# Batched latent cross-attention with rotary positions, then a tile-routed spline feed-forward layer

A Trainium2 kernel in raw Bass, and a series of changes to it. Each change is traced through the code, then its result is given.

Each engine has its own instruction stream, and counting semaphores are the only order between streams. Per batch, Vector and Pool normalise the token tiles in `xs`, the Tensor engine transposes them and ScalarE copies the result into `xT`, and projections, turned probabilities, `attend` and `out_proj` pass through PSUM banks whose `full` and `free` counters are addressed by position functions such as `pos_oc` and `pos_av`. Many operands are split into a high and a low part, the high written by ScalarE and the low by Vector or Pool. `out_proj` results are added into `acc`, which SP stores to the output, and the feed-forward of one batch runs inside the heads of the next, the last batch's in a tail, on parts of `xT` named `fy`, `fx`, `fs` and `fsel`, with `s_f` counting Vector steps and `s_fpool` counting three Pool steps per tile. At the end a scatter with accumulate adds the spline result to the output.

## The inputs

The reference program's inputs, by name, type and shape:

~~~text
x: float32 [8, 512, 1024]
ctx_2048: float32 [8, 512, 1024]
itok_BxS_0_1023: int32 [8, 512]
L0_xattn_W_kvc: float32 [1024, 256]
L0_xattn_W_dq: float32 [1024, 384]
L0_xattn_W_uq: float32 [384, 2048]
L0_xattn_W_qr: float32 [384, 1024]
L0_xattn_W_uk: float32 [256, 2048]
L0_xattn_W_kr: float32 [256, 64]
L0_xattn_W_uv: float32 [256, 2048]
L0_xattn_W_o: float32 [2048, 1024]
L0_ffn_ln_gamma: float32 [1024]
L0_ffn_ln_beta: float32 [1024]
L0_ffn_spline_bases: float32 [64, 16, 16]
L0_ffn_spline_slopes: float32 [64, 16, 16]
L0_ffn_output_scale: float32 [64]
~~~

## The kernel

This version passes the check below. Parts that the changes do not touch are left out, as marked.

~~~python
from contextlib import ExitStack
import concourse.bass as bass
from concourse import mybir
F32 = mybir.dt.float32
F32R = mybir.dt.float32r
BF16 = mybir.dt.bfloat16
I32 = mybir.dt.int32
U32 = mybir.dt.uint32
ALU = mybir.AluOpType
ACT = mybir.ActivationFunctionType
AX = mybir.AxisListType
P = 128
HALF = 512
LOOKBACK = 8
NEG = -1.0e30
BIG = 3.0e38
LN_EPS = 1e-5
ROUND = 8388608.0
GRID = 16
SLICE = 16
NT = 64
CLUSTERS = 8
def xattn_ffn_kernel(nc, x, ctx_in, seg, w_kvc, w_dq, w_uq, w_qr, w_uk, w_kr, w_uv, w_o,
                     gamma, beta, bases, slopes, oscale, cos_t, sin_t, out):
    B, T, D = x.shape
    KVC, QC = w_kvc.shape[1], w_dq.shape[1]
    R = w_kr.shape[1]
    HR = R // 2
    H = w_uq.shape[1] // P
    TT = T // P
    DB = D // P
    CB, QB = KVC // P, QC // P
    HQ = 4
    NQ = H // HQ
    SCALE = 1.0 / float(P + R) ** 0.5
    NTOK = B * T // P
# ... lines 37 to 39 left out
    CQ, DQ = 10, 14
    PAIRS = H // 2
    AN, BN, CN, DN = A0 + NQ * AQ, B0 + NQ * BQ, NQ * CQ, NQ * DQ
# ... lines 43 to 51 left out
    def pos_c(b, q, k):
        return b * CN + q * CQ + k
    def pos_d(b, q, k):
        return b * DN + q * DQ + k
    def pos_av(b, q, i):
        return pos_d(b, q, 2 + 6 * (i // 2) + i % 2)
    def pos_oc(b, q, pair, w):
        return pos_c(b, q, 2 + 4 * pair + w // 2)
    def pos_od(b, q, pair, w):
        return pos_d(b, q, 4 + 6 * pair + w // 2)
    def pos_t(b, q, i, qt):
        return b * TN + T0 + 2 * ((q * HQ + i) * TT + qt)
# ... lines 64 to 69 left out
    NF = 25
    NL = 5
    with ExitStack() as ctx:
        def sb(name, shape, dt=F32):
            return ctx.enter_context(nc.sbuf_tensor(name, shape, dt))
        def bank(name, dt=F32):
            return ctx.enter_context(nc.psum_tensor(name, [P, HALF], dt))
        def sem(name):
            return ctx.enter_context(nc.semaphore(name))
# ... lines 79 to 87 left out
        WO = [sb("w_o_pair_hi", [P, 2, D], F32R), sb("w_o_pair_lo", [P, 2, D], F32R)]
# ... lines 89 to 101 left out
        V = [sb("values_hi", [P, TT, HQ * P], F32R), sb("values_lo", [P, TT, HQ * P], F32R)]
        qh, ql = sb("q_hi", [P, T], F32R), sb("q_lo", [P, T], F32R)
        kh, kl = sb("k_hi", [P, T], F32R), sb("k_lo", [P, T], F32R)
        E = sb("exps_ring", [P, 2, T])
        Ph = [sb("probs_hi", [P, 2, T], F32R), sb("probs_lo", [P, 2, T], F32R)]
        PT = [sb("probsT_hi", [P, TT, T], F32R), sb("probsT_lo", [P, TT, T], F32R)]
# ... lines 108 to 123 left out
        mv = sb("ln_mean_var", [P, 4])
        st2 = sb("ffn_stats", [P, 2, 6])
        mv2 = sb("ffn_mean_var", [P, 8])
        gb = sb("gamma_b", [P, D])
        bb = sb("beta_b", [P, D])
        ssb = sb("slope_sign_b", [P, D], BF16)
        sl = xT[:, 0, 0:256]
        tie = sb("tie_order", [P, NT])
        ts = sb("tile_scores", [P, NT])
        cs = sb("cluster_scores", [P, CLUSTERS])
        key = sb("tile_key", [P, NT])
        kmax = sb("key_max", [P, 1])
        oh = sb("onehot", [P, NT], BF16)
# ... lines 137 to 140 left out
        fy = xT[:, 0:2, :].rearrange("p a n -> p (a n)")
        fx = xT[:, 2:4, :].rearrange("p a n -> p (a n)")
        fs = xT[:, 4:6, :].rearrange("p a n -> p (a n)")
        fsel = xT[:, 6:8, :].rearrange("p a n -> p (a n)")
        tmi = xT[:, 7, 0:T].bitcast(I32)
        idt = xT[:, 6, 0:P]
        wkr = xT[:, 5, 0:CB * R].rearrange("p (c r) -> p c r", c=CB)
        ssf = xT[:, 2:4, :].rearrange("p a n -> p (a n)")
        sgn64 = xT[:, 1, 0:SLICE]
        ssum = xT[:, 1, SLICE:2 * SLICE]
        AFTER[:] = [sem("waits_apart")]
        s_const = sem("constants_in")
        s_wkr = sem("w_kr_in_sem")
        s_sl = sem("slopes_in")
        s_iota = sem("ramps")
        s_setup = sem("setup_pool")
# ... lines 157 to 207 left out
        oh_dram = nc.dram_tensor("onehot_scratch", [NTOK, P, NT], BF16).ap()
        ss_dram = nc.dram_tensor("slope_sign_scratch", [NT, SLICE], F32).ap()
# ... lines 210 to 237 left out
        def _(sp):
            def load_dq(b):
                if not (isinstance(b, int) and b == 0):
                    wait_apart(sp, fullA, (b - 1) * AN + 4)
                    wait_apart(sp, fullB, (b - 1) * BN + 3)
                sp.dma_start(wD[:, :, :], wdq_v).then_inc(s_wd, 16)
# ... lines 244 to 247 left out
            def load_xs(b, j):
                if j >= 2:
                    wait_apart(sp, fullT, b * TN + 2 * (j - 2) + 2)
                elif not (isinstance(b, int) and b == 0):
                    wait_apart(sp, s_wolo, 2 * PAIRS * b - 1 + j)
                src = x_t[b, j] if j < TT else c_t[b, j - TT]
                sp.dma_start(xs[:, j % 2, :], src).then_inc(s_xs[j % 2], 16)
# ... lines 255 to 258 left out
            def load_qr(q):
                sp.dma_start(wqr[:, :, :], wqr_v[:, :, bass.ds(q * HQ * R, HQ * R)]).then_inc(s_wqr, 16)
            def load_uv(q):
                sp.dma_start(wuv[:, :, :], wuv_v[:, :, bass.ds(q * HQ * P, HQ * P)]).then_inc(s_wuv, 16)
# ... lines 263 to 283 left out
            def into(b, q, nxt):
# ... lines 285 to 292 left out
                if not (isinstance(b, int) and b == 0):
                    if not isinstance(q, int):
                        wait_apart(sp, s_f, ((b - 1) * TT + q) * NF)
                    wait_apart(sp, s_x1, 16 * TT * b)
                    sp.dma_start(fsel, o_t[b - 1, q] if isinstance(q, int) else
                                 o_t[b - 1, bass.ds(q, 1)].rearrange("a p d -> (a p) d")).then_inc(s_x1in, 16)
                stack_head(b, q, HQ - 1)
            def heads(b, q, nxt, q0):
                for i in range(HQ - 1):
# ... lines 302 to 307 left out
                    if i == 0:
                        load_o(b, q, 0)
                        wait_apart(sp, fullC, pos_c(b, q, 2))
                        wait_apart(sp, fullD, pos_d(b, q, 2))
                        load_uv(nxt)
                load_o(b, q, 1)
            sp.dma_start(wkr, wkr_v).then_inc(s_wkr, 16)
            sp.dma_start(cosT[:, :], cos_t).then_inc(s_const, 16)
            sp.dma_start(sinT[:, :], sin_t).then_inc(s_const, 16)
            load_xs(0, 0)
            load_xs(0, 1)
            load_dq(0)
            load_xs(0, 2)
            load_xs(0, 3)
            load_qr(0)
            for h in range(2):
                load_uq(h, h)
                load_uk(h, h)
            load_uv(0)
            load_xs(0, 4)
            load_xs(0, 5)
            load_kvc(0)
            load_xs(0, 6)
            load_xs(0, 7)
            sp.dma_start(gb[:, :], gamma.rearrange("(a n) -> a n", a=1).broadcast_to([P, D])).then_inc(s_const, 16)
            sp.dma_start(bb[:, :], beta.rearrange("(a n) -> a n", a=1).broadcast_to([P, D])).then_inc(s_const, 16)
            for t in range(TT):
                sp.dma_start(acc[:, t, :], x_t[0, t]).then_inc(s_acc, 16)
            into(0, 0, 1)
            def ffn_stores(b, q):
                k = b * TT + q
                tile = bass.ds(q, 1)
                wait_apart(sp, s_fpool, k * 3 + 1)
                sp.dma_start(o_t[b, tile].rearrange("a p d -> (a p) d"), fy).then_inc(s_z, 16)
                wait_apart(sp, s_f, k * NF + 17)
                sp.dma_start(oh_dram[bass.ds(k, 1)].rearrange("a p t -> (a p) t"), oh[:, :]).then_inc(s_oh, 16)
            def body(b, first, last):
                if not last:
                    load_dq(b + 1)
# ... lines 347 to 354 left out
                if not last:
# ... lines 356 to 360 left out
                    for t in range(TT):
                        wait_apart(sp, freeC, pos_oc(b, NQ - 1, 1, 2 * t) + 1)
                        wait_apart(sp, freeD, pos_od(b, NQ - 1, 1, 2 * t + 1) + 1)
                        sp.dma_start(o_t[b, t], acc[:, t, :]).then_inc(s_x1, 16)
                    into(b + 1, 0, 1)
                    wait_apart(sp, s_x1, 16 * TT * (b + 1))
# ... lines 367 to 384 left out
        def _(pool):
            n_set = [0]
            def setup(ins):
                n_set[0] += 1
                ins.then_inc(s_setup, 1)
                wait_apart(pool, s_setup, n_set[0])
            setup(pool.memset(idt, 0.0))
            setup(pool.affine_select(out=idt, in_=idt, compare_op=ALU.not_equal, fill=1.0,
# ... lines 393 to 397 left out
            setup(pool.iota(tmi[:, 0:NT], [[-512, CLUSTERS], [-1, NT // CLUSTERS]],
                            base=512 * (CLUSTERS - 1) + 8 * SLICE + NT // CLUSTERS - 1, channel_multiplier=0))
            setup(pool.tensor_copy(tie[:, :], tmi[:, 0:NT]))
            setup(pool.memset(run[:, 0, :], BIG))
            setup(pool.memset(run[:, 1, :], -BIG))
            setup(pool.memset(nhalf[:, :], -0.5))
            pool.dma_start(sl[0:NT, :], slopes.rearrange("t j g -> t (j g)")).then_inc(s_sl, 16)
            wait_apart(pool, s_seta, 1)
            pool.dma_start(ss_dram, sgn64[0:NT, :]).then_inc(s_ssd, 16)
            wait_apart(pool, s_ssd, 16)
            pool.dma_start(ssf, ss_dram.rearrange("(a t) j -> a (t j)", a=1).broadcast_to([P, D]))\
                .then_inc(s_ssb, 16)
            wait_apart(pool, s_ssb, 16)
            setup(pool.tensor_copy(ssb[:, :], ssf))
            def masks(b, first):
                if not first:
                    wait_apart(pool, s_sm, b * H * TT)
                    for i in range(HQ):
                        wait_apart(pool, s_stack[i], 64 * b * NQ)
                pool.dma_start(segi[:, :], seg_v[b], allow_slow_non_contiguous=True).then_inc(s_seg, 16)
                wait_apart(pool, s_seg, 16 * (b + 1))
                c = Chain(pool, s_mask, b * NM)
                c.do(pool.tensor_copy(segf[:, 0, :], segi[:, :]))
                c.do(pool.tensor_scalar(segf[:, 1, :], segf[:, 0, :], -float(LOOKBACK), None, ALU.add))
                for t in range(TT):
                    lo, hi = mtmp[:, 0, :], mtmp[:, 1, :]
                    c.do(pool.tensor_scalar(lo, kidx[:, :], segf[:, 1, t:t + 1], None, ALU.is_ge))
                    c.do(pool.tensor_scalar(hi, kidx[:, :], segf[:, 0, t:t + 1], None, ALU.is_le))
                    c.do(pool.tensor_tensor(lo, lo, hi, ALU.mult))
                    c.do(pool.tensor_scalar(mask[:, t, :], lo, 1.0, -NEG, ALU.subtract, ALU.mult))
                assert c.n == NM
            def rstds(b):
                for t in range(TT):
                    wait_apart(pool, s_ln, (b * TT + t) * NL + 4)
                    pool.tensor_tensor(mv[:, 3:4], mv[:, 2:3], nhalf[:, :], ALU.pow).then_inc(s_rstd, 1)
            def rope_lo(b, k):
                wait_apart(pool, s_rhi, rope_no(b, k) + 1)
                pool.tensor_tensor(rl[:, :, :], rr[:, :, :], rh[:, :, :].bitcast(F32), ALU.subtract)\
                    .then_inc(s_rlo, 1)
# ... lines 437 to 446 left out
            def ffn_norms(b, t, x1):
                k = b * TT + t
                base = k * NF
                wait_apart(pool, s_f, base + 4)
                pool.tensor_tensor(mv2[:, 3:4], mv2[:, 2:3], nhalf[:, :], ALU.pow).then_inc(s_rstd2, 1)
                wait_apart(pool, s_f, base + 9)
                pool.tensor_tensor(mv2[:, 7:8], mv2[:, 6:7], nhalf[:, :], ALU.pow).then_inc(s_rstd2, 1)
                wait_apart(pool, s_f, base + 10)
                pool.tensor_tensor(fy, fy, x1, ALU.add).then_inc(s_fpool, 1)
                wait_apart(pool, s_sign, k + 1)
                pool.tensor_tensor(fs, fs, ssb[:, :], ALU.mult).then_inc(s_fpool, 1)
            def ffn_select(b, t):
                base = (b * TT + t) * NF
                wait_apart(pool, s_f, base + 17)
                pool.tensor_tensor(fsel.rearrange("p (t j) -> p t j", j=SLICE),
                                   fx.rearrange("p (t j) -> p t j", j=SLICE),
                                   onehot_wide(), ALU.mult).then_inc(s_fpool, 1)
            def sort_qr(n):
                wait_apart(pool, s_wqr, 16 * (n + 1))
                for c in range(QB):
                    for j in range(2):
                        ins = pool.tensor_copy(
                            wqp[:, c, j, :].rearrange("p (h r) -> p h r", r=HR),
                            wqr[:, c, :].rearrange("p (h j r) -> p j h r", j=2, r=HR)[:, j])
                ins.then_inc(s_sorted, 1)
            rstds(0)
            sort_qr(0)
            masks(0, True)
            rope_lo(0, 0)
            k_rope_lo(0)
            sort_qr(1)
            def body(b, first, last):
                def quad(q):
                    if not first:
# ... lines 481 to 498 left out
            for t in range(TT):
                ffn_norms(B - 1, t, acc[:, t, :])
                ffn_select(B - 1, t)
            wait_apart(pool, fullD, B * DN)
            wait_apart(pool, fullC, B * CN)
            wait_apart(pool, fullA, B * AN)
            wait_apart(pool, fullB, B * BN)
# ... lines 506 to 514 left out
            for k in range(NTOK):
                if k % 8 == 0:
                    wait_apart(pool, s_gv, NG0 + (k // 8 + 1) * NGG)
                pool.indirect_dma_start(rows, bass.IndirectOffsetOnAxis(ap=idxi[:, k:k + 1], axis=0),
                                        fd[:, k, :], None, compute_op=ALU.add).then_inc(s_sc, 16)
            wait_apart(pool, s_sc, 16 * NTOK)
        @block.scalar
        def _(act):
            act.wait_ge(s_setv, 1)
            act.activation(sgn64[0:NT, :], ssum[0:NT, :], ACT.Sign).then_inc(s_seta, 1)
            def stage_turned(b, j, ctx_side):
                for half in range(2):
                    k = (TT * 2 if ctx_side else 0) + 2 * j + half
                    act.wait_ge(fullT, b * TN + k + 1)
                    if k == 0 and not (isinstance(b, int) and b <= 1):
                        act.wait_ge(s_f, (b - 1) * TT * NF)
                        act.wait_ge(s_fpool, (b - 1) * TT * 3)
                        act.wait_ge(s_z, 16 * (b - 1) * TT)
                    if k == 0 and isinstance(b, int) and b == 0:
                        act.wait_ge(s_setup, 11)
                        act.wait_ge(s_setup, 12)
                        act.wait_ge(s_ssd, 16)
                        act.wait_ge(s_setv, 7)
                    act.activation(xT[:, 4 * half:4 * half + 4, j * P:(j + 1) * P],
                                   psT[k % 2][:, :].rearrange("p (c n) -> p c n", c=4), ACT.Copy)\
                       .then_inc(freeT, 1)
            def down(ps, full, free, n, dst):
                act.wait_ge(full, n + 1)
                act.activation(dst, ps[:, :], ACT.Copy).then_inc(free, 1)
# ... lines 544 to 549 left out
            def values(b, q, kts=range(TT)):
                for kt in kts:
                    ps, full, free, n = ((psC, fullC, freeC, pos_c(b, q, kt // 2)) if kt % 2 == 0 else
                                         (psD, fullD, freeD, pos_d(b, q, kt // 2)))
                    act.wait_ge(full, n + 1)
                    act.activation(V[0][:, kt, :], ps[:, :], ACT.Copy).then_inc(s_vhi, 1)
            def k_rope_hi(b):
                act.wait_ge(s_rope, b * NR + 5)
# ... lines 558 to 564 left out
            def expo(b, q, i, qt):
                act.wait_ge(s_sm, tile_no(b, q, i, qt) + 1)
                act.activation(E[:, qt % 2, :], E[:, qt % 2, :], ACT.Exp, scale=-1.0,
                               bias=mx[:, i % 2, qt:qt + 1],
                               accum_out=rs[:, i % 2, qt:qt + 1]).then_inc(s_exp, 1)
            def probs_hi(b, q, i, qt, very_first):
                n = tile_no(b, q, i, qt)
                act.wait_ge(s_rinv, n + 1)
                if not very_first:
                    if qt < 2 and isinstance(q, int) and q == 0 and i == 0:
                        act.wait_ge(fullT, b * TN - 4 + 2 * qt + 2)
                    else:
                        act.wait_ge(fullT, pos_t(b, q, i, qt) - 2)
                act.activation(Ph[0][:, qt % 2, :], E[:, qt % 2, :], ACT.Copy,
                               scale=ri[:, i % 2, qt:qt + 1]).then_inc(s_prob, 1)
            def probs_turned(b, q, i, qt):
                for part in range(2):
                    act.wait_ge(fullT, pos_t(b, q, i, qt) + part + 1)
                    act.activation(PT[part][:, :, qt * P:(qt + 1) * P],
                                   psT[part][:, :].rearrange("p (c n) -> p c n", c=TT), ACT.Copy)\
                       .then_inc(freeT, 1)
            def attended(b, q, i):
                act.wait_ge(fullD, pos_av(b, q, i) + 1)
                act.activation(attn[0][:, i % 2, :], psD[:, :], ACT.Copy).then_inc(s_ahi, 1)
            def wo_hi(b, q, pair, j, very_first):
                n = (b * NQ + q) * 2 + pair
                act.wait_ge(s_wo[j], 16 * (n + 1))
                if not very_first:
                    act.wait_ge(fullC, pos_oc(b, q, 0, 8) if pair else pos_oc(b, q - 1, 1, 8))
                    act.wait_ge(fullD, pos_od(b, q, 0, 8) if pair else pos_od(b, q - 1, 1, 8))
                act.activation(WO[0][:, j, :], xs[:, j, :], ACT.Copy).then_inc(s_wohi, 1)
            def sign(b, t):
                act.wait_ge(s_f, (b * TT + t) * NF + 11)
                act.activation(fs, fx, ACT.Sign).then_inc(s_sign, 1)
            def prologue(b, first):
                for j in range(TT):
                    stage_turned(b, j, False)
                down(psA, fullA, freeA, b * AN, qc[:, 0, :])
                down(psB, fullB, freeB, b * BN, qc[:, 1, :])
                down(psA, fullA, freeA, b * AN + 1, qc[:, 2, :])
                stage_turned(b, 0, True)
                stage_turned(b, 1, True)
                stage_turned(b, 2, True)
                stage_turned(b, 3, True)
                rope_hi(b, 0, not first)
                down(psB, fullB, freeB, b * BN + 2, kvc[:, 0, :])
                down(psA, fullA, freeA, b * AN + 3, kvc[:, 1, :])
                k_rope_hi(b)
                q_hi(b, 0, 0)
                k_hi(b, 0, 0)
            prologue(0, True)
            def body(b, first, last):
                def head(q, i, q0, nxt=None):
                    vf = first and q0 and i == 0
                    if nxt is not None:
                        rope_hi(b, nxt, True)
                    split_early = i == HQ - 1 and nxt is None
                    if split_early:
                        wo_hi(b, q, 1, 0, False)
                        wo_hi(b, q, 1, 1, False)
                    expo(b, q, i, 0)
                    expo(b, q, i, 1)
                    probs_hi(b, q, i, 0, vf)
                    probs_hi(b, q, i, 1, vf)
                    if i > 0:
                        attended(b, q, i - 1)
                    elif not q0:
                        attended(b, q - 1, HQ - 1)
                    else:
                        values(b, 0, [1])
                    probs_turned(b, q, i, 0)
                    if i % 2 == 1 and not split_early:
                        wo_hi(b, q, i // 2, 0, first and q0 and i == 1)
                    expo(b, q, i, 2)
                    probs_hi(b, q, i, 2, False)
                    if q0 and i == 0:
                        values(b, 0, [2])
                    probs_turned(b, q, i, 1)
                    expo(b, q, i, 3)
                    if nxt is not None:
                        q_hi(b, nxt, 0)
                    elif i < HQ - 1:
                        q_hi(b, q, i + 1)
                    probs_hi(b, q, i, 3, False)
                    if q0 and i == 0:
                        values(b, 0, [3])
                    probs_turned(b, q, i, 2)
                    if nxt is not None:
                        k_hi(b, nxt, 0)
                    elif i < HQ - 1:
                        k_hi(b, q, i + 1)
                    probs_turned(b, q, i, 3)
                    if i % 2 == 1 and not split_early:
                        wo_hi(b, q, i // 2, 1, first and q0 and i == 1)
                    if i == 0 and not q0:
                        values(b, q)
                    if i == 0 and not first:
                        sign(b - 1, q)
# ... lines 663 to 677 left out
            for g in range(NTOK // 4):
                act.wait_ge(s_g, 2 + g + 1)
                act.activation(ohT[:, g * 512:(g + 1) * 512], psTb[g % 2][0:NT, 0:512], ACT.Copy)\
                   .then_inc(s_ge, 1)
        @block.vector
        def _(dve):
            dve.wait_ge(s_sl, 16)
            dve.tensor_reduce(ssum[0:NT, :], sl[0:NT, :].rearrange("p (j g) -> p j g", g=GRID), AX.X, ALU.add)\
               .then_inc(s_setv, 1)
            dve.wait_ge(s_wkr, 16)
            for c in range(2):
                dve.tensor_copy(wkra[:, :, c, :], wkr).then_inc(s_setv, 1)
                dve.tensor_scalar(wkrb[:, :, c, 0:HR], wkr[:, :, HR:R], -1.0, None, ALU.mult).then_inc(s_setv, 1)
                dve.tensor_copy(wkrb[:, :, c, HR:R], wkr[:, :, 0:HR]).then_inc(s_setv, 1)
            def norm_stats(b, t):
                xt = xs[:, t % 2, :]
                dve.wait_ge(s_xs[t % 2], 16 * (b * TT + t // 2 + 1))
                if not (isinstance(b, int) and b == 0 and t == 0):
                    dve.wait_ge(s_ln, (b * TT + t) * NL)
                c = Chain(dve, s_ln, (b * TT + t) * NL)
                for h in range(2):
                    c.do(dve.bn_stats(st[:, h, :], xt[:, h * HALF:(h + 1) * HALF]), wait=h == 1)
                c.do(dve.bn_aggr(mv[:, 0:2], st[:, :, :].rearrange("p a s -> p (a s)")))
                c.do(dve.tensor_scalar(mv[:, 2:3], mv[:, 1:2], LN_EPS, None, ALU.add), wait=False)
            def norm_x(b, t):
                xt = xs[:, t % 2, :]
                dve.wait_ge(s_rstd, b * TT + t + 1)
                dve.tensor_scalar(xt, xt, mv[:, 0:1], mv[:, 3:4], ALU.subtract, ALU.mult).then_inc(s_ln, 1)
            def rope_k(b):
                dve.wait_ge(s_rope, b * NR + 4)
                dve.wait_ge(s_rhi, b * (NQ + 1) + 1)
                dve.wait_ge(s_rlo, b * (NQ + 1) + 1)
                dve.wait_ge(fullA, b * AN + 5)
                dve.tensor_tensor(rt[:, 0, :], psA[:, :], cosT[:, :], ALU.mult).then_inc(freeA, 1)
                dve.wait_ge(fullB, b * BN + 4)
                dve.tensor_tensor(rt[:, 1, :], psB[:, :], sinT[:, :], ALU.mult).then_inc(freeB, 1)
                dve.wait_ge(freeA, b * AN + 5)
                dve.wait_ge(freeB, b * BN + 4)
                dve.tensor_tensor(rr[:, 0, :], rt[:, 0, :], rt[:, 1, :], ALU.add).then_inc(s_rope, 1)
            def rope_q(b, q):
                n = rope_no(b, q)
# ... lines 719 to 742 left out
            def values_lo(b, q, kts=range(TT)):
                for kt in kts:
                    ps, free = (psC, freeC) if kt % 2 == 0 else (psD, freeD)
                    dve.wait_ge(s_vhi, (b * NQ + q) * TT + kt + 1)
                    dve.tensor_tensor(V[1][:, kt, :], ps[:, :], V[0][:, kt, :].bitcast(F32), ALU.subtract)\
                       .then_inc(free, 1)
            def mask_scores(b, q, i, qt, head0, very_first=False):
# ... lines 750 to 755 left out
                dve.tensor_tensor_reduce(E[:, qt % 2, :], psS[qt % 2][:, :], mask[:, qt, :], -SCALE, BIG,
                                         ALU.add, ALU.min, mx[:, i % 2, qt:qt + 1]).then_inc(s_sm, 1)
            def invert(b, q, i, qt):
                dve.wait_ge(s_exp, tile_no(b, q, i, qt) + 1)
# ... lines 760 to 764 left out
                   .then_inc(s_plo, 1)
            def attended_lo(b, q, i):
                dve.wait_ge(s_ahi, b * H + q * HQ + i + 1)
                dve.tensor_tensor(attn[1][:, i % 2, :], psD[:, :], attn[0][:, i % 2, :].bitcast(F32), ALU.subtract)\
                   .then_inc(freeD, 1)
            def add_out(b, q, pair, w, first_add=False):
                half, t = w % 2, w // 2
                if w % 2 == 0:
                    ps, full, free, n = psC, fullC, freeC, pos_oc(b, q, pair, w)
                else:
                    ps, full, free, n = psD, fullD, freeD, pos_od(b, q, pair, w)
                if first_add:
                    dve.wait_ge(s_acc, 16 * TT * (b + 1))
                dve.wait_ge(full, n + 1)
                a = acc[:, t, half * HALF:(half + 1) * HALF]
                dve.tensor_tensor(a, a, ps[:, :], ALU.add).then_inc(free, 1)
            def ffn_chunks(b, t, x1, tail):
                k = b * TT + t
                c = Chain(dve, s_f, k * NF)
                def stats_x():
                    if not tail:
                        wait_apart(dve, s_x1in, 16 * (k + 1))
                    else:
                        dve.wait_ge(freeC, pos_oc(b, NQ - 1, 1, 2 * t) + 1)
                        dve.wait_ge(freeD, pos_od(b, NQ - 1, 1, 2 * t + 1) + 1)
                    for h in range(2):
                        c.do(dve.bn_stats(st2[:, h, :], x1[:, h * HALF:(h + 1) * HALF]), wait=h == 1)
                def aggregate_x():
                    c.do(dve.bn_aggr(mv2[:, 0:2], st2[:, :, :].rearrange("p a s -> p (a s)")))
                    c.do(dve.tensor_scalar(mv2[:, 2:3], mv2[:, 1:2], LN_EPS, None, ALU.add), wait=False)
                def norm():
                    dve.wait_ge(s_rstd2, 2 * k + 1)
# ... lines 797 to 802 left out
                def aggregate_norm():
                    c.do(dve.bn_aggr(mv2[:, 4:6], st2[:, :, :].rearrange("p a s -> p (a s)")))
                    c.do(dve.tensor_scalar(mv2[:, 6:7], mv2[:, 5:6], LN_EPS, None, ALU.add), wait=False)
                def scale_in():
                    c.do(dve.scalar_tensor_tensor(out=fx, in0=fy, scalar=mv2[:, 4:5], in1=gb[:, :],
                                                  op0=ALU.subtract, op1=ALU.mult))
                def shift_in():
                    dve.wait_ge(s_rstd2, 2 * k + 2)
                    c.do(dve.scalar_tensor_tensor(out=fx, in0=fx, scalar=mv2[:, 7:8], in1=bb[:, :],
                                                  op0=ALU.mult, op1=ALU.add), wait=False)
                    assert c.n == 11
                def score_tiles():
                    dve.wait_ge(s_fpool, k * 3 + 2)
                    c.do(dve.tensor_reduce(ts[:, :], fs.rearrange("p (t j) -> p t j", j=SLICE), AX.X, ALU.add))
                def choose():
                    c.do(dve.tensor_reduce(cs[:, :], ts[:, :].rearrange("p (c t) -> p c t", c=CLUSTERS),
                                           AX.X, ALU.add))
                    wide = cs[:, :].rearrange("p (c a) -> p c a", a=1).broadcast_to([P, CLUSTERS, NT // CLUSTERS])
                    c.do(dve.scalar_tensor_tensor(out=key[:, :].rearrange("p (c t) -> p c t", c=CLUSTERS),
                                                  in0=wide, scalar=4096.0,
                                                  in1=tie[:, :].rearrange("p (c t) -> p c t", c=CLUSTERS),
                                                  op0=ALU.mult, op1=ALU.add))
                    c.do(dve.scalar_tensor_tensor(out=key[:, :], in0=ts[:, :], scalar=float(NT // CLUSTERS),
                                                  in1=key[:, :], op0=ALU.mult, op1=ALU.add))
                    c.do(dve.tensor_reduce(kmax[:, :], key[:, :], AX.X, ALU.max))
                    if not (isinstance(k, int) and k == 0):
                        dve.wait_ge(s_oh, z_before(k))
                    c.do(dve.tensor_scalar(oh[:, :], key[:, :], kmax[:, 0:1], None, ALU.is_equal), wait=False)
                    assert c.n == 17
                def take_slice():
                    xk = xsl[:, k, :]
                    wait_apart(dve, s_fpool, k * 3 + 3)
                    c.do(dve.tensor_reduce(xk, fsel.rearrange("p (t j) -> p j t", j=SLICE), AX.X, ALU.add))
                    c.do(dve.tensor_reduce(mm[:, 0:1], xk, AX.X, ALU.min), wait=False)
                    c.do(dve.tensor_reduce(mm[:, 1:2], xk, AX.X, ALU.max), wait=False)
                    c.do(dve.tensor_scalar(cand[:, 2, :], oh[:, :], 1.0, -BIG, ALU.subtract, ALU.mult))
                    c.do(dve.scalar_tensor_tensor(out=cand[:, 0, :], in0=oh[:, :], scalar=mm[:, 0:1],
                                                  in1=cand[:, 2, :], op0=ALU.mult, op1=ALU.add), wait=False)
                    c.do(dve.scalar_tensor_tensor(out=cand[:, 1, :], in0=oh[:, :], scalar=mm[:, 1:2],
                                                  in1=cand[:, 2, :], op0=ALU.mult, op1=ALU.subtract))
# ... lines 843 to 850 left out
            def prologue(b):
                rope_q(b, 0)
                rope_k(b)
                q_lo(b, 0, 0)
                k_lo(b, 0, 0)
            for t in range(TT):
                norm_stats(0, t)
                norm_x(0, t)
            dve.wait_ge(s_const, 64)
            dve.wait_ge(s_setup, 11)
            prologue(0)
            def body(b, first, last):
                def head(q, i, q0, nxt=None, ffn=None):
                    head0 = q0 and i == 0
                    vf = first and head0
                    adds = (q - 1, 1) if i == 0 and not q0 else (q, 0) if i == 2 else None
                    def piece(slot):
                        for part in (ffn[i][slot] if ffn else ()):
                            part()
                    def add(*ws):
                        for w in ws if adds else ():
                            add_out(b, adds[0], adds[1], w, q0 and w == 0)
# ... lines 873 to 1014 left out
        def _(pe):
# ... lines 1016 to 1033 left out
            def down(ps, full, free, n, col):
                wait_free(free, n)
                for c in range(DB):
                    mm_ = pe.matmul(ps[:, :], wD[:, c, col * P:(col + 1) * P], xT[:, c, :],
                                    start=c == 0, stop=c == DB - 1)
                mm_.then_inc(full, 1)
# ... lines 1040 to 1062 left out
            def keys(b, q, i):
                pe.wait_ge(s_wuk[i % 2], 16 * (b * (H // 2) + q * (HQ // 2) + i // 2 + 1))
                wait_free(freeB, pos_b(b, q, 1 + i))
                for c in range(CB):
                    mm_ = pe.matmul(psB[:, :], wuk[:, i % 2, c, :], kvc[:, c, :], start=c == 0, stop=c == CB - 1)
                mm_.then_inc(fullB, 1)
            def values(b, q, kts=range(TT)):
                pe.wait_ge(s_wuv, 16 * (b * NQ + q + 1))
                for kt in kts:
                    ps, full, free, n = ((psC, fullC, freeC, pos_c(b, q, kt // 2)) if kt % 2 == 0 else
                                         (psD, fullD, freeD, pos_d(b, q, kt // 2)))
                    wait_free(free, n)
                    for c in range(CB):
                        mm_ = pe.matmul(ps[:, :], kvc[:, c, kt * P:(kt + 1) * P], wuv[:, c, :],
                                        start=c == 0, stop=c == CB - 1)
                    mm_.then_inc(full, 1)
            def scores(b, q, i, qt, very_first):
                n = tile_no(b, q, i, qt)
                if qt == 0:
                    pe.wait_ge(freeA, pos_a(b, q, 1 + i) + 1)
                    pe.wait_ge(s_khi, b * H + q * HQ + i + 1)
                    pe.wait_ge(s_stack[i], 64 * (b * NQ + q + 1))
                    if i == 0 and isinstance(q, int):
                        pe.wait_ge(s_rhi, b * (NQ + 1) + 2)
                        pe.wait_ge(s_rlo, b * (NQ + 1) + 2)
                if not (very_first and qt < 2):
                    pe.wait_ge(s_sm, n - 1)
                cols = slice(qt * P, (qt + 1) * P)
                ps = psS[qt % 2][:, :]
                pe.matmul(ps, qh[:, cols], kh[:, :], start=True, stop=False)
                pe.matmul(ps, ql[:, cols], kh[:, :], start=False, stop=False)
                pe.matmul(ps, stack[:, i, cols], krh[:, :], start=False, stop=False)
                pe.matmul(ps, stack[0:R, i, cols], krl[:, :], start=False, stop=False)
                if qt == 0:
                    pe.wait_ge(freeB, pos_b(b, q, 1 + i) + 1)
                pe.matmul(ps, qh[:, cols], kl[:, :], start=False, stop=True).then_inc(s_S, 1)
            def turn_probs(b, q, i, qt, part):
                pe.wait_ge(s_plo if part else s_prob, tile_no(b, q, i, qt) + 1)
                pe.wait_ge(freeT, pos_t(b, q, i, qt) + part - 1)
                for c in range(TT):
                    mm_ = pe.transpose(psT[part][:, c * P:(c + 1) * P].bitcast(F32R),
                                       Ph[part][:, qt % 2, c * P:(c + 1) * P], identr[:, :])
                mm_.then_inc(fullT, 1)
            def attend(b, q, i):
                pe.wait_ge(freeT, pos_t(b, q, i, TT - 1) + 2)
                if i == 0:
                    pe.wait_ge(freeC, pos_c(b, q, 2))
                pe.wait_ge(freeD, pos_av(b, q, i))
                for kt in range(TT):
                    for v, p in ((0, 0), (0, 1), (1, 0)):
                        mm_ = pe.matmul(psD[:, :], V[v][:, kt, i * P:(i + 1) * P], PT[p][:, kt, :],
                                        start=kt == 0 and v + p == 0, stop=kt == TT - 1 and v == 1)
                mm_.then_inc(fullD, 1)
            def out_proj(b, q, pair, w):
                half, t = w % 2, w // 2
                if w % 2 == 0:
                    ps, full, free, n = psC, fullC, freeC, pos_oc(b, q, pair, w)
                else:
                    ps, full, free, n = psD, fullD, freeD, pos_od(b, q, pair, w)
                if w == 0:
                    pe.wait_ge(s_wolo, 2 * ((b * NQ + q) * 2 + pair + 1))
                    pe.wait_ge(freeD, pos_od(b, q, pair, 0))
                pe.wait_ge(free, n)
                for i in range(2):
                    for a, o in ((0, 0), (0, 1), (1, 0)):
                        mm_ = pe.matmul(ps[:, :], attn[a][:, i, t * P:(t + 1) * P],
                                        WO[o][:, i, half * HALF:(half + 1) * HALF],
                                        start=i + a + o == 0, stop=i + a == 2)
                mm_.then_inc(full, 1)
            def down_q(b):
                pe.wait_ge(s_wd, 32 * b + 16)
                pe.wait_ge(freeT, b * TN + 2 * TT)
                down(psA, fullA, freeA, b * AN, 0)
                down(psB, fullB, freeB, b * BN, 1)
# ... lines 1137 to 1157 left out
            down_kv(0)
            pe.wait_ge(s_setv, 7)
            into_heads(0)
            def body(b, first, last):
                def head(q, i, q0, nxt=None):
                    vf = first and q0 and i == 0
                    outs = (q - 1, 1) if i == 0 and not q0 else (q, 0) if i == 2 else None
                    def project(*ws):
                        for w in ws if outs else ():
                            out_proj(b, outs[0], outs[1], w)
                    if nxt is not None:
                        rope_queries(b, nxt)
                    if i == HQ - 1:
                        out_proj(b, q, 0, 6)
                        out_proj(b, q, 0, 7)
                    scores(b, q, i, 0, vf)
                    scores(b, q, i, 1, vf)
                    if i > 0:
                        attend(b, q, i - 1)
                    elif not q0:
                        attend(b, q - 1, HQ - 1)
                    else:
                        values(b, 0, [1])
                    turn_probs(b, q, i, 0, 0)
                    scores(b, q, i, 2, vf)
                    turn_probs(b, q, i, 0, 1)
                    project(0, 1)
                    if q0 and i == 0:
                        values(b, 0, [2])
                    turn_probs(b, q, i, 1, 0)
                    scores(b, q, i, 3, vf)
                    turn_probs(b, q, i, 1, 1)
                    project(2, 3)
                    if q0 and i == 0:
                        values(b, 0, [3])
                    if nxt is not None:
                        queries(b, nxt, 0)
                    elif i < HQ - 1:
                        queries(b, q, i + 1)
                    turn_probs(b, q, i, 2, 0)
                    project(4)
                    turn_probs(b, q, i, 2, 1)
                    project(5)
                    if nxt is not None:
                        keys(b, nxt, 0)
                    elif i < HQ - 1:
                        keys(b, q, i + 1)
                    turn_probs(b, q, i, 3, 0)
                    if i == 0:
                        project(6)
                    turn_probs(b, q, i, 3, 1)
                    if i == 0:
                        project(7)
                    if i == 0 and not q0:
                        values(b, q)
                values(b, 0, [0])
                for i in range(HQ - 1):
                    head(0, i, True)
                with pe.Fori(1, NQ) as q:
                    head(q - 1, HQ - 1, False, q)
                    for i in range(HQ - 1):
                        head(q, i, False)
                head(NQ - 1, HQ - 1, False)
                attend(b, NQ - 1, HQ - 1)
                for t in range(TT):
                    if not last:
                        turn_stage(b + 1, t, False)
                    if t < TT - 1:
                        out_proj(b, NQ - 1, 1, 2 * t)
                        out_proj(b, NQ - 1, 1, 2 * t + 1)
# ... lines 1228 to 1239 left out
            batches(pe, body)
            pe.wait_ge(s_f, NTOK * NF)
            pe.wait_ge(freeA, B * AN)
            pe.wait_ge(freeB, B * BN)
# ... lines 1244 to 1267 left out
NM = 2 + 4 * 4
NR = 1 + 4 * 4
NG0, NGG = 2 + 15, 1 + 8 * 2 + 3
NG = NG0 + 4 * NGG
def wait_apart(eng, sem, n):
    eng.wait_ge(sem, n)
    if not isinstance(n, int):
        eng.sem_inc(AFTER[0], 1)
AFTER = []
# ... lines 1277 to 1279 left out
    def do(self, ins, wait=True):
        self.n += 1
        ins.then_inc(self.sem, 1)
        if wait:
            wait_apart(self.eng, self.sem, self.base + self.n)
_INS = ['x', 'ctx_2048', 'itok_BxS_0_1023', 'L0_xattn_W_kvc', 'L0_xattn_W_dq', 'L0_xattn_W_uq', 'L0_xattn_W_qr',
        'L0_xattn_W_uk', 'L0_xattn_W_kr', 'L0_xattn_W_uv', 'L0_xattn_W_o', 'L0_ffn_ln_gamma', 'L0_ffn_ln_beta',
        'L0_ffn_spline_bases', 'L0_ffn_spline_slopes', 'L0_ffn_output_scale']
_OUTS = [((8, 512, 1024), 'float32')]
def _rotary_tables(length, half):
# ... lines 1290 to 1294 left out
    return [_np.ascontiguousarray(_np.tile(f(ang).astype(_np.float32).T, (reps, 1))) for f in (_np.cos, _np.sin)]
def kernel(**inputs):
# ... lines 1297 to 1304 left out
    for name, a in data:
        arrays[f"in_{name}_dram"] = a
        args.append(nc.dram_tensor(f"in_{name}_dram", a.shape, _mybir.dt.from_np(a.dtype), kind="ExternalInput").ap())
    for i, (shape, dtype) in enumerate(_OUTS):
        dt = _mybir.dt.from_np(_np.dtype(dtype))
        args.append(nc.dram_tensor(f"out_{i}_dram", shape, dt, kind="ExternalOutput").ap())
# ... lines 1311 to 1315 left out
~~~

## The check

Each version is built for the chip and then run in the instruction-level simulator with its race detector on. The run must end, and the outputs must be finite and agree with the reference within bounds. A version can fail by a data race (a PSUM bank conflict among them), a semaphore race, a deadlock, NaN or inf, wrong values, a read of memory that it has not written, or a refusal by the build. The simulator fills memory that was never written with NaN and refuses most reads of bytes that still belong to an earlier tile.

## Change 1, to the kernel above

~~~diff
--- before.py
+++ after.py
@@ -768,7 +768,7 @@
                 dve.tensor_tensor(attn[1][:, i % 2, :], psD[:, :], attn[0][:, i % 2, :].bitcast(F32), ALU.subtract)\
                    .then_inc(freeD, 1)
             def add_out(b, q, pair, w, first_add=False):
-                half, t = w % 2, w // 2
+                half, t = w // TT, w % TT
                 if w % 2 == 0:
                     ps, full, free, n = psC, fullC, freeC, pos_oc(b, q, pair, w)
                 else:
@@ -784,9 +784,9 @@
                 def stats_x():
                     if not tail:
                         wait_apart(dve, s_x1in, 16 * (k + 1))
-                    else:
-                        dve.wait_ge(freeC, pos_oc(b, NQ - 1, 1, 2 * t) + 1)
-                        dve.wait_ge(freeD, pos_od(b, NQ - 1, 1, 2 * t + 1) + 1)
+                    elif t == 0:
+                        dve.wait_ge(freeC, (b + 1) * CN)
+                        dve.wait_ge(freeD, (b + 1) * DN)
                     for h in range(2):
                         c.do(dve.bn_stats(st2[:, h, :], x1[:, h * HALF:(h + 1) * HALF]), wait=h == 1)
                 def aggregate_x():
@@ -815,12 +815,13 @@
                     dve.wait_ge(s_fpool, k * 3 + 2)
                     c.do(dve.tensor_reduce(ts[:, :], fs.rearrange("p (t j) -> p t j", j=SLICE), AX.X, ALU.add))
                 def choose():
-                    c.do(dve.tensor_reduce(cs[:, :], ts[:, :].rearrange("p (c t) -> p c t", c=CLUSTERS),
+                    by_cluster = {"c": CLUSTERS}
+                    c.do(dve.tensor_reduce(cs[:, :], ts[:, :].rearrange("p (c t) -> p c t", **by_cluster),
                                            AX.X, ALU.add))
                     wide = cs[:, :].rearrange("p (c a) -> p c a", a=1).broadcast_to([P, CLUSTERS, NT // CLUSTERS])
-                    c.do(dve.scalar_tensor_tensor(out=key[:, :].rearrange("p (c t) -> p c t", c=CLUSTERS),
+                    c.do(dve.scalar_tensor_tensor(out=key[:, :].rearrange("p (c t) -> p c t", **by_cluster),
                                                   in0=wide, scalar=4096.0,
-                                                  in1=tie[:, :].rearrange("p (c t) -> p c t", c=CLUSTERS),
+                                                  in1=tie[:, :].rearrange("p (c t) -> p c t", **by_cluster),
                                                   op0=ALU.mult, op1=ALU.add))
                     c.do(dve.scalar_tensor_tensor(out=key[:, :], in0=ts[:, :], scalar=float(NT // CLUSTERS),
                                                   in1=key[:, :], op0=ALU.mult, op1=ALU.add))
~~~

The change makes `add_out` take `half` and `t` from `w // TT` and `w % TT`, moves the tail's `freeC`/`freeD` waits in `stats_x` to tile 0, and names a rearrange argument. Two things are to be checked: whether `add_out` adds each bank into the `acc` block that `out_proj` computed, and whether the `freeC`/`freeD` waits before each read of `acc[:, t, :]` cover both halves.

`out_proj` keeps `half, t = w % 2, w // 2`, and `TT` is 512 / 128 = 4. For `w = 1` it leaves tile 0, half 1 in `psD`, but `add_out` now computes half 0, tile 1 and adds that bank into `acc[:, 1, 0:512]`. Only `w = 0` and `w = 7` keep their block, so six of eight sums are misplaced.

In `stats_x` the tail waits for `(b + 1) * CN` and `(b + 1) * DN`, every increment of the batch. SP's store from `acc[:, t, :]` still waits for `pos_oc(b, NQ - 1, 1, 2 * t) + 1` and `pos_od(b, NQ - 1, 1, 2 * t + 1) + 1`. For `t = 0` that is `freeC` at 7 within the last quad, reached by the add of `w = 0`.

The block `acc[:, 0, 512:1024]` is now written by `w = 4`, at position 8: its `out_proj` waits for `freeC` at 8 and its add for `fullC` at 9. SP's DMA can thus read the row before that add, a data race during the run; misplaced sums would show only when outputs are compared.

Verdict: it fails with a data race.

Result: the version failed with a data race.

~~~text
RaceCondition: Single-core race (core 0)
READ(acc) without proper synchronization with prior op WRITE(acc) which is DVE instruction #455, but this READ is only synchronized with DVE instructions through #454. The current op is SDMA packets on HWDGE queue of SP (qSPDynamicHW) engines 0,1,2,3,4,5,6,7,8,9,10,11,12,13,14,15 (#155 on engine 0).
Prior Instruction I-5216 : DVE TensorTensor wait:S[fullC]>=39 out=[dt.float32@acc_set+512:[[4096, 128], [1, 512]]] in=[dt.float32@acc_set+512:[[4096, 128], [1, 512]], dt.float32@psC_set:[[512, 128], [1, 512]]] op=AluOpType.add  update:S[freeC]++1
[cut]
~~~

## Change 2, to the kernel above

~~~diff
--- before.py
+++ after.py
@@ -127,7 +127,7 @@
         gb = sb("gamma_b", [P, D])
         bb = sb("beta_b", [P, D])
         ssb = sb("slope_sign_b", [P, D], BF16)
-        sl = xT[:, 0, 0:256]
+        sl = acc[:, 0, 0:256]
         tie = sb("tie_order", [P, NT])
         ts = sb("tile_scores", [P, NT])
         cs = sb("cluster_scores", [P, CLUSTERS])
@@ -144,10 +144,10 @@
         fsel = xT[:, 6:8, :].rearrange("p a n -> p (a n)")
         tmi = xT[:, 7, 0:T].bitcast(I32)
         idt = xT[:, 6, 0:P]
-        wkr = xT[:, 5, 0:CB * R].rearrange("p (c r) -> p c r", c=CB)
-        ssf = xT[:, 2:4, :].rearrange("p a n -> p (a n)")
-        sgn64 = xT[:, 1, 0:SLICE]
-        ssum = xT[:, 1, SLICE:2 * SLICE]
+        wkr = acc[:, 1, 0:CB * R].rearrange("p (c r) -> p c r", c=CB)
+        ssf = acc[:, 2, :]
+        sgn64 = acc[:, 3, 0:SLICE]
+        ssum = acc[:, 3, SLICE:2 * SLICE]
         AFTER[:] = [sem("waits_apart")]
         s_const = sem("constants_in")
         s_wkr = sem("w_kr_in_sem")
@@ -311,12 +311,12 @@
                         wait_apart(sp, fullD, pos_d(b, q, 2))
                         load_uv(nxt)
                 load_o(b, q, 1)
+            load_xs(0, 0)
+            load_xs(0, 1)
+            load_dq(0)
             sp.dma_start(wkr, wkr_v).then_inc(s_wkr, 16)
             sp.dma_start(cosT[:, :], cos_t).then_inc(s_const, 16)
             sp.dma_start(sinT[:, :], sin_t).then_inc(s_const, 16)
-            load_xs(0, 0)
-            load_xs(0, 1)
-            load_dq(0)
             load_xs(0, 2)
             load_xs(0, 3)
             load_qr(0)
@@ -331,6 +331,8 @@
             load_xs(0, 7)
             sp.dma_start(gb[:, :], gamma.rearrange("(a n) -> a n", a=1).broadcast_to([P, D])).then_inc(s_const, 16)
             sp.dma_start(bb[:, :], beta.rearrange("(a n) -> a n", a=1).broadcast_to([P, D])).then_inc(s_const, 16)
+            wait_apart(sp, s_setup, 12)
+            wait_apart(sp, s_setv, 7)
             for t in range(TT):
                 sp.dma_start(acc[:, t, :], x_t[0, t]).then_inc(s_acc, 16)
             into(0, 0, 1)
@@ -401,14 +403,6 @@
             setup(pool.memset(run[:, 0, :], BIG))
             setup(pool.memset(run[:, 1, :], -BIG))
             setup(pool.memset(nhalf[:, :], -0.5))
-            pool.dma_start(sl[0:NT, :], slopes.rearrange("t j g -> t (j g)")).then_inc(s_sl, 16)
-            wait_apart(pool, s_seta, 1)
-            pool.dma_start(ss_dram, sgn64[0:NT, :]).then_inc(s_ssd, 16)
-            wait_apart(pool, s_ssd, 16)
-            pool.dma_start(ssf, ss_dram.rearrange("(a t) j -> a (t j)", a=1).broadcast_to([P, D]))\
-                .then_inc(s_ssb, 16)
-            wait_apart(pool, s_ssb, 16)
-            setup(pool.tensor_copy(ssb[:, :], ssf))
             def masks(b, first):
                 if not first:
                     wait_apart(pool, s_sm, b * H * TT)
@@ -469,7 +463,15 @@
                             wqp[:, c, j, :].rearrange("p (h r) -> p h r", r=HR),
                             wqr[:, c, :].rearrange("p (h j r) -> p j h r", j=2, r=HR)[:, j])
                 ins.then_inc(s_sorted, 1)
+            pool.dma_start(sl[0:NT, :], slopes.rearrange("t j g -> t (j g)")).then_inc(s_sl, 16)
             rstds(0)
+            wait_apart(pool, s_seta, 1)
+            pool.dma_start(ss_dram, sgn64[0:NT, :]).then_inc(s_ssd, 16)
+            wait_apart(pool, s_ssd, 16)
+            pool.dma_start(ssf, ss_dram.rearrange("(a t) j -> a (t j)", a=1).broadcast_to([P, D]))\
+                .then_inc(s_ssb, 16)
+            wait_apart(pool, s_ssb, 16)
+            setup(pool.tensor_copy(ssb[:, :], ssf))
             sort_qr(0)
             masks(0, True)
             rope_lo(0, 0)
@@ -520,8 +522,6 @@
             wait_apart(pool, s_sc, 16 * NTOK)
         @block.scalar
         def _(act):
-            act.wait_ge(s_setv, 1)
-            act.activation(sgn64[0:NT, :], ssum[0:NT, :], ACT.Sign).then_inc(s_seta, 1)
             def stage_turned(b, j, ctx_side):
                 for half in range(2):
                     k = (TT * 2 if ctx_side else 0) + 2 * j + half
@@ -532,9 +532,6 @@
                         act.wait_ge(s_z, 16 * (b - 1) * TT)
                     if k == 0 and isinstance(b, int) and b == 0:
                         act.wait_ge(s_setup, 11)
-                        act.wait_ge(s_setup, 12)
-                        act.wait_ge(s_ssd, 16)
-                        act.wait_ge(s_setv, 7)
                     act.activation(xT[:, 4 * half:4 * half + 4, j * P:(j + 1) * P],
                                    psT[k % 2][:, :].rearrange("p (c n) -> p c n", c=4), ACT.Copy)\
                        .then_inc(freeT, 1)
@@ -599,6 +596,9 @@
             def prologue(b, first):
                 for j in range(TT):
                     stage_turned(b, j, False)
+                if first:
+                    act.wait_ge(s_setv, 1)
+                    act.activation(sgn64[0:NT, :], ssum[0:NT, :], ACT.Sign).then_inc(s_seta, 1)
                 down(psA, fullA, freeA, b * AN, qc[:, 0, :])
                 down(psB, fullB, freeB, b * BN, qc[:, 1, :])
                 down(psA, fullA, freeA, b * AN + 1, qc[:, 2, :])
~~~

The change moves the setup staging buffers from `xT` to `acc`, reorders the setup work on three queues, and makes SP wait on `s_setup` and `s_setv` before loading `acc`. Two things are to be checked: whether those waits cover the last use of `sl`, `wkr`, `ssf`, `sgn64` and `ssum`, and whether the reordered waits, through `rstds`, `s_seta` and SP's loads, form no cycle.

`s_setv` gets one increment from the reduce that reads `sl` and three from each of two trips over `wkr`, so SP's wait for 7 needs every read of both. ACT reads `ssum` and raises `s_seta`. Pool waits for that, then for `s_ssd` of the DMA that reads `sgn64`, then for `s_ssb`, and only then copies `ssf` into `ssb`. That copy is its last `setup` call, the one ACT's old wait for `s_setup` at 12 guarded. SP's two waits therefore follow all five buffers' last use.

Pool issues the `sl` load, runs `rstds(0)`, and only then waits for `s_seta`. Vector's setup needs `sl` and `wkr`; SP issues `wkr` behind three loads that wait for nothing. The norms need `s_rstd` from `rstds`. ACT's four `stage_turned` calls need transposed tiles and `s_setup` at 11, and its Sign needs `s_setv` at 1. None of these needs `s_seta`. SP has issued batch 0's `xs` loads and the constant loads before its new waits, so the chain runs one way.

Verdict: it passes the check.

Result: the version passed the check.

## Change 3, on top of change 2

~~~diff
--- before.py
+++ after.py
@@ -339,7 +339,7 @@
             def ffn_stores(b, q):
                 k = b * TT + q
                 tile = bass.ds(q, 1)
-                wait_apart(sp, s_fpool, k * 3 + 1)
+                wait_apart(sp, s_fpool, k * 3 + 2)
                 sp.dma_start(o_t[b, tile].rearrange("a p d -> (a p) d"), fy).then_inc(s_z, 16)
                 wait_apart(sp, s_f, k * NF + 17)
                 sp.dma_start(oh_dram[bass.ds(k, 1)].rearrange("a p t -> (a p) t"), oh[:, :]).then_inc(s_oh, 16)
@@ -445,12 +445,14 @@
                 pool.tensor_tensor(mv2[:, 3:4], mv2[:, 2:3], nhalf[:, :], ALU.pow).then_inc(s_rstd2, 1)
                 wait_apart(pool, s_f, base + 9)
                 pool.tensor_tensor(mv2[:, 7:8], mv2[:, 6:7], nhalf[:, :], ALU.pow).then_inc(s_rstd2, 1)
+                wait_apart(pool, s_sign, k + 1)
+                pool.tensor_tensor(fs, fs, ssb[:, :], ALU.mult).then_inc(s_fpool, 1)
                 wait_apart(pool, s_f, base + 10)
                 pool.tensor_tensor(fy, fy, x1, ALU.add).then_inc(s_fpool, 1)
-                wait_apart(pool, s_sign, k + 1)
-                pool.tensor_tensor(fs, fs, ssb[:, :], ALU.mult).then_inc(s_fpool, 1)
             def ffn_select(b, t):
-                base = (b * TT + t) * NF
+                k = b * TT + t
+                base = k * NF
+                wait_apart(pool, s_fpool, k * 3 + 2)
                 wait_apart(pool, s_f, base + 17)
                 pool.tensor_tensor(fsel.rearrange("p (t j) -> p t j", j=SLICE),
                                    fx.rearrange("p (t j) -> p t j", j=SLICE),
@@ -681,14 +683,6 @@
                    .then_inc(s_ge, 1)
         @block.vector
         def _(dve):
-            dve.wait_ge(s_sl, 16)
-            dve.tensor_reduce(ssum[0:NT, :], sl[0:NT, :].rearrange("p (j g) -> p j g", g=GRID), AX.X, ALU.add)\
-               .then_inc(s_setv, 1)
-            dve.wait_ge(s_wkr, 16)
-            for c in range(2):
-                dve.tensor_copy(wkra[:, :, c, :], wkr).then_inc(s_setv, 1)
-                dve.tensor_scalar(wkrb[:, :, c, 0:HR], wkr[:, :, HR:R], -1.0, None, ALU.mult).then_inc(s_setv, 1)
-                dve.tensor_copy(wkrb[:, :, c, HR:R], wkr[:, :, 0:HR]).then_inc(s_setv, 1)
             def norm_stats(b, t):
                 xt = xs[:, t % 2, :]
                 dve.wait_ge(s_xs[t % 2], 16 * (b * TT + t // 2 + 1))
@@ -812,7 +806,7 @@
                                                   op0=ALU.mult, op1=ALU.add), wait=False)
                     assert c.n == 11
                 def score_tiles():
-                    dve.wait_ge(s_fpool, k * 3 + 2)
+                    dve.wait_ge(s_fpool, k * 3 + 1)
                     c.do(dve.tensor_reduce(ts[:, :], fs.rearrange("p (t j) -> p t j", j=SLICE), AX.X, ALU.add))
                 def choose():
                     c.do(dve.tensor_reduce(cs[:, :], ts[:, :].rearrange("p (c t) -> p c t", c=CLUSTERS),
@@ -856,6 +850,14 @@
             for t in range(TT):
                 norm_stats(0, t)
                 norm_x(0, t)
+            dve.wait_ge(s_sl, 16)
+            dve.tensor_reduce(ssum[0:NT, :], sl[0:NT, :].rearrange("p (j g) -> p j g", g=GRID), AX.X, ALU.add)\
+               .then_inc(s_setv, 1)
+            dve.wait_ge(s_wkr, 16)
+            for c in range(2):
+                dve.tensor_copy(wkra[:, :, c, :], wkr).then_inc(s_setv, 1)
+                dve.tensor_scalar(wkrb[:, :, c, 0:HR], wkr[:, :, HR:R], -1.0, None, ALU.mult).then_inc(s_setv, 1)
+                dve.tensor_copy(wkrb[:, :, c, HR:R], wkr[:, :, 0:HR]).then_inc(s_setv, 1)
             dve.wait_ge(s_const, 64)
             dve.wait_ge(s_setup, 11)
             prologue(0)
@@ -1103,16 +1105,20 @@
                     mm_ = pe.transpose(psT[part][:, c * P:(c + 1) * P].bitcast(F32R),
                                        Ph[part][:, qt % 2, c * P:(c + 1) * P], identr[:, :])
                 mm_.then_inc(fullT, 1)
-            def attend(b, q, i):
-                pe.wait_ge(freeT, pos_t(b, q, i, TT - 1) + 2)
+            def attend(b, q, i, part):
+                tiles = TT if i % 2 == 0 or part == 1 else TT // 2
+                cols = slice(0, T) if i % 2 == 0 else slice(part * (T // 2), (part + 1) * (T // 2))
+                pe.wait_ge(freeT, pos_t(b, q, i, tiles - 1) + 2)
                 if i == 0:
                     pe.wait_ge(freeC, pos_c(b, q, 2))
-                pe.wait_ge(freeD, pos_av(b, q, i))
+                if i % 2 == 0 or part == 0:
+                    pe.wait_ge(freeD, pos_av(b, q, i))
                 for kt in range(TT):
                     for v, p in ((0, 0), (0, 1), (1, 0)):
-                        mm_ = pe.matmul(psD[:, :], V[v][:, kt, i * P:(i + 1) * P], PT[p][:, kt, :],
+                        mm_ = pe.matmul(psD[:, cols], V[v][:, kt, i * P:(i + 1) * P], PT[p][:, kt, cols],
                                         start=kt == 0 and v + p == 0, stop=kt == TT - 1 and v == 1)
-                mm_.then_inc(fullD, 1)
+                if part == 1:
+                    mm_.then_inc(fullD, 1)
             def out_proj(b, q, pair, w):
                 half, t = w % 2, w // 2
                 if w % 2 == 0:
@@ -1173,9 +1179,9 @@
                     scores(b, q, i, 0, vf)
                     scores(b, q, i, 1, vf)
                     if i > 0:
-                        attend(b, q, i - 1)
+                        attend(b, q, i - 1, 1)
                     elif not q0:
-                        attend(b, q - 1, HQ - 1)
+                        attend(b, q - 1, HQ - 1, 1)
                     else:
                         values(b, 0, [1])
                     turn_probs(b, q, i, 0, 0)
@@ -1202,6 +1208,8 @@
                         keys(b, nxt, 0)
                     elif i < HQ - 1:
                         keys(b, q, i + 1)
+                    if i % 2 == 1:
+                        attend(b, q, i, 0)
                     turn_probs(b, q, i, 3, 0)
                     if i == 0:
                         project(6)
@@ -1218,7 +1226,7 @@
                     for i in range(HQ - 1):
                         head(q, i, False)
                 head(NQ - 1, HQ - 1, False)
-                attend(b, NQ - 1, HQ - 1)
+                attend(b, NQ - 1, HQ - 1, 1)
                 for t in range(TT):
                     if not last:
                         turn_stage(b + 1, t, False)
~~~

The change splits `attend` for odd heads into two column parts, swaps the `fs` and `fy` steps in `ffn_norms` with adjusted `s_fpool` counts, and moves vector setup after the norms. Two things are to be checked: whether both parts of `attend` leave `psD` complete and undisturbed before `fullD` rises, and whether every `s_fpool` count stands for the step its waiter needs.

For odd `i`, part 0 fills columns 0 to 255 of `psD` once `freeT` reaches `pos_t(b, q, i, 1) + 2`, when `PT` holds `qt` 0 and 1, and once `freeD` reaches `pos_av(b, q, i)`. Part 1 fills columns 256 to 511 after `qt` 3. Between them PE issues only `turn_probs` into `psT` and the next head's `scores` into `psS`. Part 1's `start` clears the bank's written bits but, by the Trainium skill's PSUM page, not its data, and part 0's sums are complete. Matmuls finish in program order, so the one `fullD` increment follows both parts. Even `i` runs part 1 alone at full width.

Per tile `s_fpool` now counts the `fs` multiply, the `fy` add, then `ffn_select`. `score_tiles` reads `fs` at `k * 3 + 1`, `ffn_stores` reads `fy` at `k * 3 + 2`, `take_slice` reads `fsel` at `k * 3 + 3`. `ffn_select` waits for `k * 3 + 2`, so the add's read of `x1` precedes its write. The moved Vector setup blocks no norm: Pool runs `rstds(0)` before it waits for `s_seta`.

Verdict: it passes the check.

Result: the version passed the check.

## Change 4, on top of change 3

~~~diff
--- before.py
+++ after.py
@@ -450,9 +450,7 @@
                 wait_apart(pool, s_f, base + 10)
                 pool.tensor_tensor(fy, fy, x1, ALU.add).then_inc(s_fpool, 1)
             def ffn_select(b, t):
-                k = b * TT + t
-                base = k * NF
-                wait_apart(pool, s_fpool, k * 3 + 2)
+                base = (b * TT + t) * NF
                 wait_apart(pool, s_f, base + 17)
                 pool.tensor_tensor(fsel.rearrange("p (t j) -> p t j", j=SLICE),
                                    fx.rearrange("p (t j) -> p t j", j=SLICE),
~~~

The change removes from `ffn_select` the Pool's wait for `s_fpool` to reach `k * 3 + 2`. Two things are to be checked: whether the add into `fy` has finished reading `x1`, which can be `fsel`, before `ffn_select` writes `fsel`, and whether `s_fpool` at `k * 3 + 2` and `k * 3 + 3` still stands for the finished steps that `ffn_stores` and `take_slice` need.

Outside the tail, SP's DMA brings the tile into `fsel` and raises `s_x1in`, so `pool.tensor_tensor(fy, fy, x1, ALU.add)` reads `fsel`. `ffn_select` overwrites all of `fsel`, and its one remaining wait is `s_f` at `base + 17`. Steps 12 to 17 start at `score_tiles`, which waits for `s_fpool` at `k * 3 + 1`. That count comes from the `fs` multiply, issued before the add.

The multiply finishes, Pool issues the add, Vector scores and chooses, `s_f` reaches `base + 17`, and Pool issues the write of `fsel`. No semaphore stands between the add's read and this write, which the check counts as a data race. By the Trainium skill's GPSIMD page each core finishes its share before starting the next instruction, and both instructions keep to the same partitions, so a chip would not be harmed.

At the second place three increments per tile remain, multiply, add, select. `ffn_stores` counts two and `take_slice` three, so those counts keep their meaning. The conflict lies in `fsel` alone.

Verdict: it fails with a data race.

Result: the version failed with a data race.

~~~text
RaceCondition: Single-core race (core 0)
WRITE(xT) without proper synchronization with prior op READ(xT) which is Pool instruction #129, but this WRITE is only synchronized with Pool instructions through #128.
Prior Instruction I-1540 :  PL TensorTensor out=[dt.float32@xT_set:[[4096, 128], [1, 1024]]] in=[dt.float32@xT_set:[[4096, 128], [1, 1024]], dt.float32@xT_set+3072:[[4096, 128], [1, 1024]]] op=AluOpType.add  update:S[ffn_pool]++1
Current Instruction I-1561 :  PL TensorTensor out=[dt.float32@xT_set+3072:[[4096, 128], [1, 1024]]] in=[dt.float32@xT_set+1024:[[4096, 128], [1, 1024]], dt.bfloat16@onehot_set:[[64, 128], [1, 64], [0, 16]]] op=AluOpType.mult  update:S[ffn_pool]++1
~~~

## Change 5, to the kernel above

~~~diff
--- before.py
+++ after.py
@@ -633,7 +633,7 @@
                     else:
                         values(b, 0, [1])
                     probs_turned(b, q, i, 0)
-                    if i % 2 == 1 and not split_early:
+                    if i % 2 == 1:
                         wo_hi(b, q, i // 2, 0, first and q0 and i == 1)
                     expo(b, q, i, 2)
                     probs_hi(b, q, i, 2, False)
~~~

The change drops `not split_early` from the condition on the first later `wo_hi` call, so a head with `split_early` set issues it for slot 0 again. Two things are to be checked: whether the increments of `s_wohi` match the counts its waiters expect, and whether every write of `WO[0][:, 0, :]` is ordered against loads of `xs[:, 0, :]` and reads of `WO`.

In a head with `split_early` set, `wo_hi(b, q, 1, 0, False)` and `wo_hi(b, q, 1, 1, False)` are issued at the top. The changed line issues slot 0 again, so `s_wohi` rises `2 * PAIRS + 1` times per batch, while PE's wait `2 * ((b * NQ + q) * 2 + pair + 1)` still counts two low halves per pair. From the next batch on, each `s_wohi` count arrives at least one copy early. That is a second fault, and it needs the next batch's heads.

The repeat reads `xs[:, 0, :]`. Its waits are `s_wo[0]` at `16 * (n + 1)`, met by the load the early copy used, and `fullC` and `fullD` from pair 0, which protect pair 0's reads of `WO`. None is on `s_xs[0]`.

SP's `load_xs` for tile 0 of the next batch waits only for `s_wolo` at `2 * PAIRS * b - 1 + j`, which is the slot 0 low half belonging to the early copy. SP may then write `xs[:, 0, :]` while the repeat is still to read it: a data race that can put rows of `x` into `WO[0][:, 0, :]`.

Verdict: it fails with a data race.

Result: the version failed with a data race.

~~~text
RaceCondition: Single-core race (core 0)
READ(x_stage) without proper synchronization with prior op WRITE(x_stage) that updates x_in0 to 80, but this READ only waited on x_in0 >= 64. The prior op is SDMA packets on HWDGE queue of SP (qSPDynamicHW) engines 0,1,2,3,4,5,6,7,8,9,10,11,12,13,14,15 (#146 on engine 0).
Prior Instruction I-339 :  SP DMACopy wait:S[w_o_lo_done]>=15 out=[dt.float32@x_stage_set:[[2048, 128], [1, 1024]]] in=[dt.float32@in_x_dram_set+524288:[[1024, 128], [1, 1024]]] queue=qSPDynamicHW mode=Copy oob_is_err=True cce_op=AluOpType.bypass single_packet=False ant_dge_precooked=True  update:S[x_in0]+=16
[cut]
~~~

## Change 6, on top of change 3

~~~diff
--- before.py
+++ after.py
@@ -445,14 +445,12 @@
                 pool.tensor_tensor(mv2[:, 3:4], mv2[:, 2:3], nhalf[:, :], ALU.pow).then_inc(s_rstd2, 1)
                 wait_apart(pool, s_f, base + 9)
                 pool.tensor_tensor(mv2[:, 7:8], mv2[:, 6:7], nhalf[:, :], ALU.pow).then_inc(s_rstd2, 1)
+                wait_apart(pool, s_f, base + 10)
+                pool.tensor_tensor(fy, fy, x1, ALU.add).then_inc(s_fpool, 1)
                 wait_apart(pool, s_sign, k + 1)
                 pool.tensor_tensor(fs, fs, ssb[:, :], ALU.mult).then_inc(s_fpool, 1)
-                wait_apart(pool, s_f, base + 10)
-                pool.tensor_tensor(fy, fy, x1, ALU.add).then_inc(s_fpool, 1)
             def ffn_select(b, t):
-                k = b * TT + t
-                base = k * NF
-                wait_apart(pool, s_fpool, k * 3 + 2)
+                base = (b * TT + t) * NF
                 wait_apart(pool, s_f, base + 17)
                 pool.tensor_tensor(fsel.rearrange("p (t j) -> p t j", j=SLICE),
                                    fx.rearrange("p (t j) -> p t j", j=SLICE),
~~~

The change puts the add into `fy` ahead of the `fs` multiply in `ffn_norms` and removes the `s_fpool` wait from `ffn_select`. Two things are to be checked: whether the wait for `k * 3 + 1` in `score_tiles` covers the multiply of `fs` by `ssb`, and whether `s_f` at `base + 17` orders the write of `fsel` after the add's read of `x1`.

Pool now issues the add into `fy` first, so `s_fpool` at `k * 3 + 1` stands for the add and `k * 3 + 2` for the `fs` multiply. `score_tiles` still waits with `dve.wait_ge(s_fpool, k * 3 + 1)` and then reduces `fs`. The add needs only `s_f` at `base + 10`. ACT's `sign`, which fills `fs`, needs `base + 11`, and the multiply needs `s_sign` at `k + 1`.

Once the add raises the count, Vector, past its step 11, may start the reduce while Pool is still multiplying `fs` in place. The count does not cover ACT's write either. In the last batch's tail that is a second gap at the same read, and the multiply is the last write the read conflicts with. This is a data race, and the scores can lack the slope signs.

At the second place, `s_f` reaches `base + 17` through `score_tiles` at step 12 and five steps of `choose`. Step 12 waits for the add's own increment, so the add has read `x1` before `ffn_select` writes `fsel`. That order holds without the removed wait; `score_tiles` alone breaks.

Verdict: it fails with a data race.

Result: the version failed with a data race.

~~~text
RaceCondition: Single-core race (core 0)
READ(xT) without proper synchronization with prior op WRITE(xT) which is Pool instruction #129, but this READ is only synchronized with Pool instructions through #128.
Prior Instruction I-1540 :  PL TensorTensor out=[dt.float32@xT_set+2048:[[4096, 128], [1, 1024]]] in=[dt.float32@xT_set+2048:[[4096, 128], [1, 1024]], dt.bfloat16@slope_sign_b_set:[[1024, 128], [1, 1024]]] op=AluOpType.mult  update:S[ffn_pool]++1
Current Instruction I-5438 : DVE TensorReduce wait:S[ffn_pool]>=R[DVE_tmp_5435] out=[dt.float32@tile_scores_set:[[64, 128], [1, 64]]] in=[dt.float32@xT_set+2048:[[4096, 128], [16, 64], [1, 16]]] op=AluOpType.add axis=AxisListType.X  update:S[ffn_steps]++1
~~~
